# A change to a kernel

A Trainium2 kernel in raw Bass. Each change is traced through the code before it is run; then its result is given, and at the end why.

## The inputs

From the reference program:

~~~python
kernel_name = 'mk_vit_tower_d1_tok_img1024_r4_1e751f'
~~~

The reference program's inputs, by name, type and shape:

~~~text
x: float32 [2, 1, 1024, 256]
L0_tok_W1: float32 [256, 128]
L0_tok_b1: float32 [128]
L0_tok_W2: float32 [128, 1]
L0_tok_b2: float32 [1]
L0_attn_W_kv: float32 [256, 64]
L0_attn_g_kv: float32 [64]
L0_attn_W_kdec: float32 [64, 256]
L0_attn_W_vdec: float32 [64, 256]
L0_attn_W_q: float32 [256, 128]
L0_attn_W_qdec: float32 [128, 256]
L0_attn_W_krope: float32 [256, 512]
L0_attn_W_qrope: float32 [128, 512]
L0_attn_W_o: float32 [256, 256]
L0_ffn_gate_weight: float32 [8, 256]
L0_ffn_gate_up_proj: float32 [8, 512, 256]
L0_ffn_down_proj: float32 [8, 256, 256]
L0_ffn_similarity_matrix: float32 [8, 8]
~~~

## The kernel

This version passes the check below. Parts that the changes do not touch are left out, as marked.

~~~python
from contextlib import ExitStack
import concourse.bass as bass
from concourse import mybir
F32 = mybir.dt.float32
F32R = mybir.dt.float32r
ALU = mybir.AluOpType
ACT = mybir.ActivationFunctionType
AX = mybir.AxisListType
P = 128
B, T, D = 2, 1024, 256
TT = B * T // P
BT = T // P
DC = D // P
HEADS, CON, ROPE = 16, 16, 32
HD = CON + ROPE
J = 4
G = HEADS // J
KVR, QR = 64, 128
E, F = 8, 256
FC = F // P
TOKH = 128
W = 512
# ... lines 23 to 25 left out
class Chain:
    def __init__(self, eng, sem, base=0):
        self.eng, self.sem, self.base, self.n = eng, sem, base, 0
    def did(self, ins):
        self.n += 1
        ins.then_inc(self.sem, 1)
        return ins
    def settle(self):
        self.eng.wait_ge(self.sem, self.base + self.n)
# ... lines 35 to 37 left out
def three(pe, out, stat, mov, first=True, last=True):
    (sh, sl), (mh, ml) = stat, mov
    pe.matmul(out, sh, mh, start=first, stop=False)
    pe.matmul(out, sh, ml, start=False, stop=False)
    return pe.matmul(out, sl, mh, start=False, stop=last)
def prepare(nc, d, k):
    with ExitStack() as ctx:
        def sb(name, shape, dt=F32):
            return ctx.enter_context(nc.sbuf_tensor(name, shape, dt))
        def sem(name):
            return ctx.enter_context(nc.semaphore(name))
# ... lines 49 to 90 left out
        hid_ps, hid_ready, en_ps = sem("hid_ps"), sem("hid_ready"), sem("en_ps")
        diff_ready, exp_ready, var_ready, sd_ready = (sem(n) for n in ("diff_ready", "exp_ready", "var_ready", "sd_ready"))
        xn_ready, turned, hi_ready, lo_ready = (sem(n) for n in ("xn_ready", "turned", "hi_ready", "lo_ready"))
        low_split, const_ready, kv_ps, kv_sq, kv_mean, kv_sd = (sem(n) for n in (
            "low_split", "const_ready", "kv_ps", "kv_sq", "kv_mean", "kv_sd"))
        qc_ps, qc_hi, qc_lo = sem("qc_ps"), sem("qc_hi"), sem("qc_lo")
        kvn_ready, kv_turned, kv_hi, kv_split = sem("kvn_ready"), sem("kv_turned"), sem("kv_hi"), sem("kv_split")
        dve_step, pool_step, mask_in = sem("dve_step"), sem("pool_step"), sem("mask_in")
        with nc.Block() as block:
            @block.sync
            def _(sp):
# ... lines 102 to 106 left out
                sp.dma_start(b2[:], d["b2"].rearrange("(p a) -> p a", a=1).to_broadcast([P, 1])).then_inc(tok_w_in, 16)
# ... lines 108 to 110 left out
                sp.dma_start(gkv[:], d["g_kv"].rearrange("(a r) -> a r", a=1).to_broadcast([P, KVR])).then_inc(low_w_in, 16)
                sp.dma_start(wkr[:], d["W_krope"].rearrange("(c p) n -> p c n", p=P)).then_inc(dec_w_in, 16)
                sp.dma_start(wqx[:, :, 0:J * ROPE], d["W_qrope"].rearrange("p (g n) -> p g n", g=G)).then_inc(dec_w_in, 16)
                sp.dma_start(wqx[:, :, J * ROPE:J * HD], d["W_qdec"].rearrange("p (g n) -> p g n", g=G)).then_inc(dec_w_in, 16)
                for r in range(2):
                    rows = slice(r * KVR, (r + 1) * KVR)
                    sp.dma_start(wkx[rows, :, 0:J * CON], d["W_kdec"].rearrange("p (g n) -> p g n", g=G)).then_inc(dec_w_in, 16)
                    sp.dma_start(wkx[rows, :, J * CON:], d["W_vdec"].rearrange("p (g n) -> p g n", g=G)).then_inc(dec_w_in, 16)
                sp.dma_start(k["cos"][:], d["cos"].rearrange("(t p) r -> p t r", p=P)).then_inc(tab_in, 16)
                sp.dma_start(k["sin"][:], d["sin"].rearrange("(t p) r -> p t r", p=P)).then_inc(tab_in, 16)
                sp.wait_ge(tab_in, 32)
            @block.gpsimd
            def _(pool):
# ... lines 124 to 136 left out
                step.settle()
                pool.tensor_copy(k["ident_r"][:], k["ident"][:])
                pool.tensor_copy(k["mask_qk"][:], mask1[:])
                pool.tensor_copy(k["mask_kq"][:], mask2[:]).then_inc(const_ready, 1)
                pool.wait_ge(low_w_in, 48)
                step.did(pool.tensor_copy(wqh[:], wq[:]))
                step.did(pool.tensor_copy(wkvh[:], wkv[:]))
                step.settle()
                pool.tensor_tensor(wql[:], wq[:], wqh[:].bitcast(F32), ALU.subtract)
                pool.tensor_tensor(wkvl[:], wkv[:], wkvh[:].bitcast(F32), ALU.subtract).then_inc(low_split, 1)
                pool.wait_ge(dec_w_in, 16 * 7)
                for raw, name in ((wkr, "wkr"), (wqx, "wqx"), (wkx, "wkx")):
                    step.did(pool.tensor_copy(k[name + "h"][:], raw[:]))
                step.settle()
                for raw, name in ((wkr, "wkr"), (wqx, "wqx"), (wkx, "wkx")):
# ... lines 152 to 158 stand in the diff
                for i in range(4):
                    t = 4 * n + i
                    last = pe.matmul(ps[2][:, t:t + 1], hid[:, n % 2, i * P:(i + 1) * P], w2[:], start=True, stop=True)
                last.then_inc(en_ps, 1)
            @block.tensor
            def _(pe):
                pe.wait_ge(xT_in, 32)
                pe.wait_ge(tok_w_in, 64)
                for n in range(NW):
                    if n >= 2:
                        pe.wait_ge(hid_ready, n - 1)
                    for c in range(DC):
                        last = pe.matmul(ps[n % 2][:], w1[:, c, :], xT[:, c, n * W:(n + 1) * W],
# ... lines 172 to 177 left out
                for n in range(NW):
                    pe.wait_ge(xn_ready, 4 * n + 4)
                    for c in range(DC):
# ... lines 181 to 186 left out
                        last.then_inc(turned, 1)
                pe.wait_ge(low_split, 1)
                for n in range(NW):
                    pe.wait_ge(lo_ready, DC * n + 2)
                    cols = slice(n * W, (n + 1) * W)
                    for t in range(4 * n, 4 * n + 4):
                        tok = slice(t * P, (t + 1) * P)
# ... lines 194 to 212 left out
            def _(act):
# ... lines 214 to 220 left out
                act.activation(ex[:], de[:], ACT.Exp).then_inc(exp_ready, 1)
# ... lines 222 to 243 left out
            def _(dve):
# ... lines 245 to 251 left out
                dve.tensor_tensor(de[:], en[:], en[:], ALU.subtract).then_inc(diff_ready, 1)
# ... lines 253 to 267 left out
                dve.tensor_scalar(ve[:], mv[:, :, 1], 1e-5, None, ALU.add).then_inc(var_ready, 1)
# ... lines 269 to 271 left out
                for t in range(TT):
                    dve.tensor_scalar(xn[:, t, :], k["h"][:, t, :], mv[:, t, 0:1], rstd[:, t:t + 1],
                                      ALU.subtract, ALU.mult).then_inc(xn_ready, 1)
                for n in range(NW):
                    for c in range(DC):
                        m = n * DC + c
                        dve.wait_ge(hi_ready, m + 1)
                        dve.tensor_tensor(k["xl"][:, c, n * W:(n + 1) * W], ps[4 + m % 4][:],
                                          k["xh"][:, c, n * W:(n + 1) * W].bitcast(F32), ALU.subtract).then_inc(lo_ready, 1)
                for n in range(NW):
                    dve.wait_ge(qc_hi, n + 1)
                    dve.tensor_tensor(k["ql"][:, n * W:(n + 1) * W], ps[n % 2][:],
                                      k["qh"][:, n * W:(n + 1) * W].bitcast(F32), ALU.subtract).then_inc(qc_lo, 1)
# ... lines 285 to 287 left out
                dve.tensor_scalar(kvm[:], kvr[:], 1.0 / KVR, 1e-6, ALU.mult, ALU.add).then_inc(kv_mean, 1)
# ... lines 289 to 295 left out
                step.settle()
                for r in range(2):
                    last = dve.tensor_tensor(kvd[:, :, r * KVR:(r + 1) * KVR], kvn[:],
                                             gkv[:].rearrange("p (a r) -> p a r", a=1).to_broadcast([P, TT, KVR]), ALU.mult)
                last.then_inc(kvn_ready, 1)
                dve.wait_ge(const_ready, 1)
                for n in range(NW):
                    dve.wait_ge(kv_hi, n + 1)
                    dve.scalar_tensor_tensor(out=kvtmp(k, n), in0=kvhi[:, n % 2, :].bitcast(F32), scalar=lowrow[:, 0:1],
                                             in1=ps[4 + n][:], op0=ALU.mult, op1=ALU.add).then_inc(kv_split, 1)
def kvtmp(k, n):
    return k["kv"][:, n * W:(n + 1) * W]
def chunks():
    for t in range(BT):
        for ck in range(t // 4 + 1):
            yield t, ck, min(W, (t + 1) * P - ck * W)
def steps():
    for c in range(BT // 4):
        for kt in range(4 * c + 4):
# ... lines 315 to 322 stand in the diff
            return ctx.enter_context(nc.sbuf_tensor(name, shape, dt))
# ... lines 324 to 340 stand in the diff
        prep = [ctx.enter_context(nc.psum_tensor(f"prep{i}", [P, W], F32)) for i in range(2)]
        mxp = [ctx.enter_context(nc.psum_tensor(f"mxp{i}", [P, W], F32)) for i in range(2)]
        sc = [ctx.enter_context(nc.psum_tensor(f"sc{i}", [P, W], F32)) for i in range(2)]
# ... lines 344 to 572 stand in the diff
            return ctx.enter_context(nc.sbuf_tensor(name, shape, dt))
        def sem(name):
            return ctx.enter_context(nc.semaphore(name))
        att, h, ident = k["att"], k["h"], k["ident"]
        wo = sb("wo", [P, DC, D])
        attT = sb("attT", [P, DC, B * T])
        stats = sb("stats2", [P, TT, 6])
        mv = sb("mv2", [P, TT, 2])
        ve = sb("ve2", [P, TT])
        sd = sb("sd2", [P, TT])
        rstd = sb("rstd2", [P, TT])
        xn = att
        yT = attT
        yh = k["xh"]
        yl = k["xl"]
# ... lines 588 to 599 left out
        S = {n: sb("s_" + n, [P, TT]) for n in ("mx", "sum", "r", "m1", "m2", "c", "w1", "w2", "t")}
        rank = sb("rank", [P, E])
        M = {n: sb("m_" + n, [P, E, E]) for n in ("sim", "ms", "eq", "cd", "map", "id", "t")}
        V = {n: sb("v_" + n, [P, E]) for n in ("pres", "prim", "neg", "bs", "c", "go", "stay")}
# ... lines 604 to 607 left out
        (wo_in, gw_in, at_turned, at_ready, o_ps, h_ready, var_ready, sd_ready, xn_ready, y_turned, y_full, y_hi, y_lo,
         lg_ps, lg_max, ex_ready, pres_ready, pres_ps, cb_ready, w_split, gu_ps, sg_ready, hm_ready,
         hmh_ready, hml_ready, w_hi, dn_ps, acc_done, dve_step, pool_step, out_done, const2) = (sem(n) for n in (
# ... lines 611 to 614 left out
        ex_in = [sem(f"ex_in{u}") for u in range(2)]
        with nc.Block() as block:
            @block.sync
            def _(sp):
                sp.dma_start(wo[:], d["W_o"].rearrange("(c p) n -> p c n", p=P)).then_inc(wo_in, 16)
                sp.dma_start(gw[:], d["gateT"].rearrange("(c p) e -> p c e", p=P)).then_inc(gw_in, 16)
                sp.dma_start(M["sim"][:].rearrange("p a b -> p (a b)"),
                             d["sim"].rearrange("a b -> (a b)").rearrange("(o n) -> o n", o=1).to_broadcast([P, E * E])).then_inc(gw_in, 16)
                with sp.Fori(0, E // 2) as e2:
                    for u in range(2):
                        e = e2 * 2 + u
                        sp.wait_ge(w_split, 1 + e2 * 2 if u == 0 else e2 * 2)
                        sp.dma_start(gu[:, u], d["guT"][bass.ds(e, 1)].rearrange("o (c p) f -> p (o c) f", p=P)).then_inc(ex_in[u], 16)
                        sp.dma_start(dn[:, u], d["dnT"][bass.ds(e, 1)].rearrange("o (c p) f -> p (o c) f", p=P)).then_inc(ex_in[u], 16)
# ... lines 629 to 632 left out
            def _(pool):
                pool.iota(iot[:], pattern=[[-1, E]], base=E, channel_multiplier=0,
                          allow_small_or_imprecise_dtypes=True).then_inc(pool_step, 1)
# ... lines 636 to 648 left out
            def _(pe):
# ... lines 650 to 685 left out
                def up(e2, u, n):
                    it = e2 * (2 * NW) + u * NW + n
                    cols = slice(n * W, (n + 1) * W)
# ... lines 689 to 697 left out
                def down(e2, u, n):
# ... lines 699 to 701 left out
                    for i in range(4):
                        pe.wait_ge(acc_done, 1 + it)
                        tok = slice(i * P, (i + 1) * P)
# ... lines 705 to 715 left out
            def _(act):
# ... lines 717 to 729 left out
                for n in range(NW):
                    for c in range(DC):
                        m = n * DC + c
                        cols = slice(n * W, (n + 1) * W)
# ... lines 734 to 752 left out
            def _(dve):
                step = Chain(dve, dve_step)
                def did(ins):
                    step.did(ins)
                    step.settle()
# ... lines 758 to 774 left out
                for n in range(NW):
                    for c in range(DC):
                        m = n * DC + c
                        cols = slice(n * W, (n + 1) * W)
# ... lines 779 to 786 left out
                did(dve.tensor_reduce(S["mx"][:], lg, AX.X, ALU.max))
# ... lines 788 to 801 left out
                dve.tensor_reduce(V["pres"][:], R["f1"][:].rearrange("p t e -> p e t"), AX.X, ALU.add).then_inc(pres_ready, 1)
# ... lines 803 to 835 left out
                dve.tensor_reduce(R["cb"][:], prod[:], AX.X, ALU.add).then_inc(cb_ready, 1)
                dve.wait_ge(cb_ready, 1)
                head_start(dve, hm_ready, acc_done)
                with dve.Fori(0, E // 2) as e2:
                    for u in range(2):
                        for n in range(NW):
                            it = e2 * (2 * NW) + u * NW + n
                            r = n % 2
                            for fc in range(FC):
                                dve.wait_ge(sg_ready, it * FC + fc + 1)
                                dve.tensor_tensor(hm[:, r, fc, :], sg[:, r, fc, :], ps[2 * fc + 1][:], ALU.mult).then_inc(hm_ready, 1)
                            for fc in range(FC):
                                dve.wait_ge(hmh_ready, it * FC + fc + 1)
                                dve.tensor_tensor(hml[:, r, fc, :], hm[:, r, fc, :], hmh[:, r, fc, :].bitcast(F32), ALU.subtract).then_inc(hml_ready, 1)
                            for i in range(4):
                                t = 4 * n + i
                                dve.wait_ge(dn_ps, 1 + it * 4 + i + 1)
                                last = dve.scalar_tensor_tensor(out=h[:, t, :], in0=ps[4 + i][:, 0:D],
                                                                scalar=R["cb"][:, t, bass.ds(e2 * 2 + u, 1)], in1=h[:, t, :],
                                                                op0=ALU.mult, op1=ALU.add)
                            last.then_inc(acc_done, 1)
def tower(nc, d):
    with ExitStack() as ctx:
        def sb(name, shape, dt=F32):
            return ctx.enter_context(nc.sbuf_tensor(name, shape, dt))
        k = {
            "h": sb("h", [P, TT, D]),
            "cos": sb("cos", [P, BT, ROPE]), "sin": sb("sin", [P, BT, ROPE]),
# ... lines 864 to 870 stand in the diff
                return inner.enter_context(nc.sbuf_tensor(name, shape, dt))
            att = sb("att", [P, TT, D])
            k.update({
                "qh": sbi("qh", [P, B * T], F32R), "ql": sbi("ql", [P, B * T], F32R), "kv": sbi("kv", [P, B * T], F32R),
# ... lines 875 to 888 stand in the diff
            'L0_attn_W_vdec', 'L0_attn_W_q', 'L0_attn_W_qdec', 'L0_attn_W_krope', 'L0_attn_W_qrope', 'L0_attn_W_o']
def kernel(**inputs):
    import numpy as np
    import concourse.bacc as bacc
    from concourse.bass_utils import run_bass_kernel_spmd
    nc = bacc.Bacc("TRN2", target_bir_lowering=False, num_devices=1, dynamic_dma_scratch_size=1024)
    nc.disable_value_cache = True
    x = np.asarray(inputs["x"])
    tokens = x.reshape(B * T, D)
    arrays = {n.split("_", 2)[2]: np.ascontiguousarray(inputs[n]) for n in _WEIGHTS}
    arrays["x"] = np.ascontiguousarray(tokens)
    arrays["xT"] = np.ascontiguousarray(tokens.T)
    arrays["gateT"] = np.ascontiguousarray(np.asarray(inputs["L0_ffn_gate_weight"]).T)
# ... lines 902 to 904 left out
    inv_freq = 1.0 / 10000.0 ** (np.arange(0, ROPE, 2, dtype=np.float32) / ROPE)
    freqs = np.outer(np.arange(T, dtype=np.float32), inv_freq)
    arrays["cos"] = np.cos(np.concatenate([freqs, freqs], -1)).astype(np.float32)
# ... lines 908 to 914 left out
~~~

## The check

Each version is built for the chip and then run in the instruction-level simulator with its race detector on. The run must end, and the outputs must be finite and agree with the reference within bounds. A version can fail by a data race, a semaphore race, a deadlock, NaN or inf, wrong values, a read of memory that it has not written, or a refusal by the build. The simulator fills memory that was never written with NaN and refuses most reads of bytes that still belong to an earlier tile. The race detector takes semaphore waits and drains, with what follows from them, as order. Queue order serves between TensorE's matmuls and transposes, except in the row-tile case below; on another engine it does not order a compute instruction's write after an earlier compute instruction's read, whatever the distance. It also counts as data races, when nothing orders them, two engines on one PSUM bank and 32-partition quadrant, reads included; two matmuls from different row tiles of one tiling mode into one bank and quadrant; and two Pool instructions in which different Q7 cores both read or both write the same 16 partitions, the cores being counted from each operand's start partition. A wait on an engine's compute instruction covers its earlier compute instructions. Most reads of SBUF or PSUM bytes last written under another tensor's name are refused, padding included.

## Change 1, to the kernel above

~~~diff
--- before.py
+++ after.py
@@ -152,7 +152,7 @@
                     pool.tensor_tensor(k[name + "l"][:], raw[:], k[name + "h"][:].bitcast(F32), ALU.subtract)
                 step.did(pool.memset(k["vst"][:], 0.0))
                 step.settle()
-                step.did(pool.memset(k["vst"][:, :, :, CON:CON + 1], 1.0))
+                step.did(pool.memset(k["vst"][:, :, :, :, CON:CON + 1], 1.0))
                 step.settle()
             def energies(pe, n):
                 pe.wait_ge(hid_ready, n + 1)
@@ -315,8 +315,38 @@
             yield c, kt, max(0, kt - 4 * c) * P
 CH = list(chunks())
 ST = list(steps())
-NCH, NST = J * len(CH), len(ST)
-NSU = J * NST
+NC, NS = len(CH), len(ST)
+RAWS = 4
+PROBS = 4
+TILES = ((0, 3), (3, 6), (6, 8), (8, 8))
+def slot(tiles):
+    first_x, x = 2, 0
+    share = {7: 2, 8: 2}
+    where = dict(zip((2, 5, 8), range(*tiles)))
+    for u in range(NS):
+        yield "S", u
+        if u < 2:
+            yield "T", u
+        if u in where:
+            yield "P", where[u]
+        if u >= first_x:
+            for _ in range(share.get(u, 1)):
+                yield "X", x
+                x += 1
+        if u:
+            yield "V", u - 1
+    yield "V", NS - 1
+    yield "M", 0
+    yield "O", 0
+def slots(g, last):
+    for b in range(B):
+        half = g * 2 + b
+        final = last and b == B - 1
+        for j in range(J):
+            more = not (final and j == J - 1)
+            tiles = (0, 0) if final else TILES[j]
+            ev = [e for e in slot(tiles) if more or e[0] not in "TXM"]
+            yield half * J + j, half, j, b, ev
 def attention(nc, k):
     with ExitStack() as ctx:
         def sb(name, shape, dt=F32):
@@ -324,17 +354,17 @@
         def sem(name):
             return ctx.enter_context(nc.semaphore(name))
         SCALE = float(1.0 / (float(HD) ** 0.5))
-        raw = sb("raw", [P, 2, 7 * J * CON])
+        raw = sb("raw", [P, RAWS, 7 * J * CON])
         roc = sb("roc", [P, 2, 2 * J, ROPE])
         ros = sb("ros", [P, 2, 2 * J, ROPE])
         kraw = sb("kraw", [P, 2, J, HD])
-        qd = sb("qd", [P, BT, J, 2, HD])
-        khl = sb("khl", [P, BT, J, 2, HD], F32R)
-        prob = sb("prob", [P, 8, W])
-        mx = sb("mx", [P, J, BT])
-        mcol = sb("mcol", [P, J, BT, 2], F32R)
-        osb = sb("osb", [P, W])
-        rcp = sb("rcp", [P, 4, J])
+        qd = sb("qd", [P, 2, BT, J, 2, HD])
+        khl = sb("khl", [P, 2, BT, J, 2, HD], F32R)
+        prob = sb("prob", [P, PROBS, W])
+        mx = sb("mx", [P, 2, BT])
+        mcol = sb("mcol", [P, 2, BT, 2], F32R)
+        osb = sb("osb", [P, 2 * P])
+        rcp = sb("rcp", [P, BT])
         kst, qa, qb = k["kst"], k["qa"], k["qb"]
         xh, xl, qh, ql, kv, vst, att = (k[n] for n in ("xh", "xl", "qh", "ql", "kv", "vst", "att"))
         ident, ident_r, mask_qk, mask_kq = (k[n] for n in ("ident", "ident_r", "mask_qk", "mask_kq"))
@@ -344,229 +374,266 @@
         acc = ctx.enter_context(nc.psum_tensor("acc", [P, W], F32))
         otr = ctx.enter_context(nc.psum_tensor("otr", [P, W], F32))
         (proj_done, raw_ready, arr_ready, k_turned, q_turned, kst_ready, qa_ready, qb_ready, max_ps, max_taken,
-         mcol_ready, m_turned, mrow_ready, score_ps, exp_done, av_done, scores_done, o_taken, o_turned, att_ready,
-         pool_step, dve_step) = (sem(n) for n in (
+         mcol_ready, m_turned, mrow_ready, score_ps, exp_done, av_done, o_taken, o_turned, att_ready,
+         pool_step, dve_step, o_step) = (sem(n) for n in (
              "proj_done", "raw_ready", "arr_ready", "k_turned", "q_turned", "kst_ready", "qa_ready", "qb_ready",
              "max_ps", "max_taken", "mcol_ready", "m_turned", "mrow_ready", "score_ps", "exp_done", "av_done",
-             "scores_done", "o_taken", "o_turned", "att_ready", "at_pool_step", "at_dve_step"))
+             "o_taken", "o_turned", "att_ready", "at_pool_step", "at_dve_step", "o_step"))
+        def next_half(g, b):
+            return (g, 1) if b == 0 else (g + 1, 0)
         with nc.Block() as block:
             @block.tensor
             def _(pe):
-                def project(g, b, half):
-                    for t in range(BT):
-                        if t == 0:
-                            pe.wait_ge(kst_ready, 1 + 8 * half)
-                        elif t == 1:
-                            pe.wait_ge(qb_ready, 1 + 8 * half)
-                        else:
-                            pe.wait_ge(raw_ready, BT * half + t - 1)
-                        out = prep[t % 2]
-                        tok = slice((b * BT + t) * P, (b * BT + t + 1) * P)
-                        cols = bass.ds(g * J * ROPE, J * ROPE)
-                        for c in range(DC):
-                            three(pe, out[:, 0:J * ROPE], (xh[:, c, tok], xl[:, c, tok]),
-                                  (k["wkrh"][:, c, cols], k["wkrl"][:, c, cols]), c == 0, c == DC - 1)
-                        three(pe, out[:, J * ROPE:J * (ROPE + HD)], (qh[:, tok], ql[:, tok]),
-                              (k["wqxh"][:, bass.ds(g, 1), :], k["wqxl"][:, bass.ds(g, 1), :]))
-                        o = out[:, J * (ROPE + HD):7 * J * CON]
-                        pe.matmul(o, kv[:, tok], k["wkxh"][:, bass.ds(g, 1), :], start=True, stop=False)
-                        pe.matmul(o, kv[:, tok], k["wkxl"][:, bass.ds(g, 1), :], start=False, stop=True).then_inc(proj_done, 1)
-                def turn(half):
-                    pe.wait_ge(raw_ready, BT * half + BT)
-                    for m in range(2 * J):
-                        j, hh = m // 2, m % 2
-                        if j == 0:
-                            pe.wait_ge(arr_ready, 1 + BT * half + 4 * hh + 4)
-                        if m:
-                            pe.wait_ge(kst_ready, 1 + 8 * half + m)
+                def project(g, b, n, t, turned):
+                    if t >= 2:
+                        pe.wait_ge(raw_ready, n * BT + (t - 1))
+                    if turned is not None:
+                        pe.wait_ge(kst_ready, 1 + turned)
+                        pe.wait_ge(qb_ready, 1 + turned)
+                    out = prep[t % 2]
+                    tok = slice((b * BT + t) * P, (b * BT + t + 1) * P)
+                    cols = bass.ds(g * J * ROPE, J * ROPE)
+                    for c in range(DC):
+                        three(pe, out[:, 0:J * ROPE], (xh[:, c, tok], xl[:, c, tok]),
+                              (k["wkrh"][:, c, cols], k["wkrl"][:, c, cols]), c == 0, c == DC - 1)
+                    three(pe, out[:, J * ROPE:J * (ROPE + HD)], (qh[:, tok], ql[:, tok]),
+                          (k["wqxh"][:, bass.ds(g, 1), :], k["wqxl"][:, bass.ds(g, 1), :]))
+                    o = out[:, J * (ROPE + HD):7 * J * CON]
+                    pe.matmul(o, kv[:, tok], k["wkxh"][:, bass.ds(g, 1), :], start=True, stop=False)
+                    pe.matmul(o, kv[:, tok], k["wkxl"][:, bass.ds(g, 1), :], start=False, stop=True).then_inc(proj_done, 1)
+                def turn(hd, j, b, hh, projected):
+                    pe.wait_ge(raw_ready, projected)
+                    pe.wait_ge(kst_ready, 1 + hd * 2 + hh)
+                    for i in range(4):
+                        last = pe.transpose(prep[0][0:2 * HD, i * P:(i + 1) * P],
+                                            khl[:, b, 4 * hh + i, j].rearrange("p a r -> p (a r)").bitcast(F32), ident[:])
+                    last.then_inc(k_turned, 1)
+                    pe.wait_ge(qb_ready, 1 + hd * 2 + hh)
+                    for i in range(4):
+                        last = pe.transpose(prep[1][0:2 * HD, i * P:(i + 1) * P],
+                                            qd[:, b, 4 * hh + i, j].rearrange("p a r -> p (a r)"), ident[:])
+                    last.then_inc(q_turned, 1)
+                def maximum(hd, r, x):
+                    t, ck, w = CH[x]
+                    pe.wait_ge(kst_ready, 1 + hd * 2 + (1 + t // 4))
+                    pe.wait_ge(qb_ready, 1 + hd * 2 + (1 + t // 4))
+                    if x < 2:
+                        pe.wait_ge(mrow_ready, 1 + hd * 2)
+                    else:
+                        pe.wait_ge(max_taken, 1 + hd * NC + (x - 1))
+                    out = mxp[x % 2]
+                    q = slice(t * P, (t + 1) * P)
+                    diagonal = ck == t // 4
+                    keys = kst[0:2 * HD, r, ck * W:ck * W + w]
+                    pe.matmul(out[:, 0:w], qa[0:2 * HD, r, q], keys, start=True, stop=False)
+                    last = pe.matmul(out[:, 0:w], qb[0:2 * HD, r, q], keys, start=False, stop=not diagonal)
+                    if diagonal:
+                        last = pe.matmul(out[:, w - P:w], ident_r[:], mask_qk[:], start=False, stop=True)
+                    last.then_inc(max_ps, 1)
+                def turn_maxima(hd, r):
+                    pe.wait_ge(mcol_ready, hd + 1)
+                    for hh in range(2):
                         for i in range(4):
-                            last = pe.transpose(prep[0][0:2 * HD, i * P:(i + 1) * P],
-                                                khl[:, 4 * hh + i, j].rearrange("p a r -> p (a r)").bitcast(F32), ident[:])
-                        last.then_inc(k_turned, 1)
-                        if m:
-                            pe.wait_ge(qb_ready, 1 + 8 * half + m)
-                        for i in range(4):
-                            last = pe.transpose(prep[1][0:2 * HD, i * P:(i + 1) * P],
-                                                qd[:, 4 * hh + i, j].rearrange("p a r -> p (a r)"), ident[:])
-                        last.then_inc(q_turned, 1)
-                def maxima(half):
-                    for j in range(J):
-                        pe.wait_ge(kst_ready, 1 + 8 * half + 2 * j + 2)
-                        pe.wait_ge(qb_ready, 1 + 8 * half + 2 * j + 2)
-                        for i, (t, ck, w) in enumerate(CH):
-                            x = len(CH) * j + i
-                            pe.wait_ge(max_taken, 1 + NCH * half + max(x - 1, 0))
-                            out = mxp[x % 2]
-                            q = slice(t * P, (t + 1) * P)
-                            diagonal = ck == t // 4
-                            keys = kst[0:2 * HD, j, ck * W:ck * W + w]
-                            pe.matmul(out[:, 0:w], qa[0:2 * HD, j, q], keys, start=True, stop=False)
-                            last = pe.matmul(out[:, 0:w], qb[0:2 * HD, j, q], keys, start=False, stop=not diagonal)
-                            if diagonal:
-                                last = pe.matmul(out[:, w - P:w], ident_r[:], mask_qk[:], start=False, stop=True)
-                            last.then_inc(max_ps, 1)
-                def turn_maxima(half):
-                    pe.wait_ge(mcol_ready, half + 1)
-                    for m in range(2 * J):
-                        j, hh = m // 2, m % 2
-                        pe.wait_ge(mrow_ready, 1 + 8 * half + max(m - 1, 0))
-                        for i in range(4):
-                            last = pe.transpose(mxp[m % 2][0:2, i * P:(i + 1) * P],
-                                                mcol[:, j, 4 * hh + i, :].bitcast(F32), ident[:])
+                            last = pe.transpose(mxp[hh][0:2, i * P:(i + 1) * P],
+                                                mcol[:, r, 4 * hh + i, :].bitcast(F32), ident[:])
                         last.then_inc(m_turned, 1)
-                def score(half, s):
-                    c, kt, lo = ST[s]
-                    for j in range(J):
-                        x = J * s + j
-                        if kt == 0:
-                            pe.wait_ge(mrow_ready, 1 + 8 * half + 2 * j + c + 1)
-                        pe.wait_ge(exp_done, 1 + NSU * half + max(x - 1, 0))
-                        q = slice(c * W + lo, (c + 1) * W)
-                        key = slice(kt * P, (kt + 1) * P)
-                        out = sc[x % 2]
-                        diagonal = kt >= 4 * c
-                        pe.matmul(out[:, lo:W], kst[:, j, key], qa[:, j, q], start=True, stop=False)
-                        last = pe.matmul(out[:, lo:W], kst[0:2 * HD, j, key], qb[0:2 * HD, j, q], start=False, stop=not diagonal)
-                        if diagonal:
-                            last = pe.matmul(out[:, lo:lo + P], ident_r[:], mask_kq[:], start=False, stop=True)
-                        last.then_inc(score_ps, 1)
-                def values(half, s):
-                    c, kt, lo = ST[s]
-                    pe.wait_ge(exp_done, 1 + NSU * half + J * (s + 1))
+                def score(hd, r, u):
+                    c, kt, lo = ST[u]
                     if kt == 0:
-                        pe.wait_ge(o_taken, 1 + 2 * half + c)
-                    for j in range(J):
-                        last = pe.matmul(acc[32 * j:32 * j + 32, lo:W], vst[:, kt, j, :], prob[:, (J * s + j) % 8, lo:W],
-                                         start=(kt == 0), stop=(kt == 4 * c + 3))
+                        pe.wait_ge(mrow_ready, 1 + hd * 2 + (c + 1))
+                    pe.wait_ge(exp_done, 1 + hd * NS + (u - 1) if u else 1 + hd * NS)
+                    q = slice(c * W + lo, (c + 1) * W)
+                    key = slice(kt * P, (kt + 1) * P)
+                    out = sc[u % 2]
+                    diagonal = kt >= 4 * c
+                    pe.matmul(out[:, lo:W], kst[:, r, key], qa[:, r, q], start=True, stop=False)
+                    last = pe.matmul(out[:, lo:W], kst[0:2 * HD, r, key], qb[0:2 * HD, r, q], start=False, stop=not diagonal)
+                    if diagonal:
+                        last = pe.matmul(out[:, lo:lo + P], ident_r[:], mask_kq[:], start=False, stop=True)
+                    last.then_inc(score_ps, 1)
+                def values(hd, j, b, u):
+                    c, kt, lo = ST[u]
+                    pe.wait_ge(exp_done, 1 + hd * NS + (u + 1))
+                    if u == 0:
+                        pe.wait_ge(o_taken, 1 + hd)
+                    for i in range(lo // P, 4):
+                        last = pe.matmul(acc[32 * i:32 * i + 32, c * P:(c + 1) * P], vst[:, b, kt, j, :],
+                                         prob[:, u % PROBS, i * P:(i + 1) * P], start=(kt == 0), stop=(kt == 4 * c + i))
                     last.then_inc(av_done, 1)
-                def turn_outputs(half, c):
-                    pe.wait_ge(o_taken, 1 + 2 * half + c + 1)
-                    pe.wait_ge(att_ready, 1 + 2 * half + c)
-                    for i in range(4):
-                        last = pe.transpose(otr[:, i * P:(i + 1) * P], osb[:, i * P:(i + 1) * P], ident[:])
+                def turn_output(hd):
+                    pe.wait_ge(o_taken, 1 + hd + 1)
+                    pe.wait_ge(att_ready, 1 + hd)
+                    for c in range(2):
+                        last = pe.transpose(otr[:, c * P:(c + 1) * P], osb[:, c * P:(c + 1) * P], ident[:])
                     last.then_inc(o_turned, 1)
+                def group(g, last):
+                    for hd, half, j, b, events in slots(g, last):
+                        ng, nb = next_half(g, b)
+                        nj, tb = (j + 1, b) if j < J - 1 else (0, nb)
+                        before = 0 if last and b == B - 1 else TILES[j][0]
+                        for what, i in events:
+                            if what == "S":
+                                score(hd, j % 2, i)
+                            elif what == "V":
+                                values(hd, j, b, i)
+                            elif what == "T":
+                                if j == J - 1 and i == 0:
+                                    pe.wait_ge(arr_ready, 1 + half * BT + 2 * BT)
+                                turn(hd + 1, nj, tb, i, half * BT + (BT + before))
+                            elif what == "X":
+                                maximum(hd + 1, nj % 2, i)
+                            elif what == "M":
+                                turn_maxima(hd + 1, nj % 2)
+                            elif what == "P":
+                                project(ng, nb, half + 1, i, hd * 2 + 4)
+                            else:
+                                turn_output(hd)
                 head_start(pe, k_turned, q_turned, av_done, o_turned)
-                with pe.Fori(0, G) as g:
-                    for b in range(B):
-                        half = g * 2 + b
-                        project(g, b, half)
-                        turn(half)
-                        maxima(half)
-                        turn_maxima(half)
-                        for s in range(NST):
-                            score(half, s)
-                            if s:
-                                values(half, s - 1)
-                            if s == 5:
-                                turn_outputs(half, 0)
-                        values(half, NST - 1)
-                        turn_outputs(half, 1)
+                for t in range(BT):
+                    project(0, 0, 0, t, None)
+                pe.wait_ge(arr_ready, 1 + BT)
+                for hh in range(2):
+                    turn(0, 0, 0, hh, BT)
+                for x in range(NC):
+                    maximum(0, 0, x)
+                turn_maxima(0, 0)
+                with pe.Fori(0, G - 1) as g:
+                    group(g, False)
+                group(G - 1, True)
             @block.scalar
             def _(act):
-                def raws(half):
-                    for t in range(BT):
-                        act.wait_ge(proj_done, BT * half + t + 1)
-                        act.wait_ge(arr_ready, 1 + BT * half + max(t - 1, 0))
-                        act.activation(raw[:, t % 2, :], prep[t % 2][:, 0:7 * J * CON], ACT.Copy).then_inc(raw_ready, 1)
-                def operands(half):
-                    act.wait_ge(av_done, 1 + NST * half)
-                    for m in range(2 * J):
-                        j, hh = m // 2, m % 2
-                        cols = slice(hh * W, (hh + 1) * W)
-                        act.wait_ge(k_turned, 1 + 8 * half + m + 1)
-                        act.activation(kst[0:2 * HD, j, cols], prep[0][0:2 * HD, :], ACT.Copy).then_inc(kst_ready, 1)
-                        act.wait_ge(q_turned, 1 + 8 * half + m + 1)
-                        act.activation(qa[0:2 * HD, j, cols], prep[1][0:2 * HD, :], ACT.Copy).then_inc(qa_ready, 1)
-                def exps(half):
-                    for s, (c, kt, lo) in enumerate(ST):
-                        act.wait_ge(av_done, 1 + NST * half + max(s - 1, 0))
-                        for j in range(J):
-                            x = J * s + j
-                            act.wait_ge(score_ps, NSU * half + x + 1)
-                            act.activation(prob[:, x % 8, lo:W], sc[x % 2][:, lo:W], ACT.Exp, scale=SCALE).then_inc(exp_done, 1)
+                def take_raw(n, t):
+                    act.wait_ge(proj_done, n * BT + (t + 1))
+                    if not (isinstance(n, int) and n * BT + t < RAWS):
+                        act.wait_ge(arr_ready, 1 + n * BT + (t + 1 - RAWS))
+                    act.activation(raw[:, t % RAWS, :], prep[t % 2][:, 0:7 * J * CON], ACT.Copy).then_inc(raw_ready, 1)
+                def operands(hd, r, hh):
+                    cols = slice(hh * W, (hh + 1) * W)
+                    act.wait_ge(k_turned, 1 + hd * 2 + (hh + 1))
+                    if not (isinstance(hd, int) and hd < 2):
+                        act.wait_ge(av_done, 1 + hd * NS - NS)
+                    act.activation(kst[0:2 * HD, r, cols], prep[0][0:2 * HD, :], ACT.Copy).then_inc(kst_ready, 1)
+                    act.wait_ge(q_turned, 1 + hd * 2 + (hh + 1))
+                    act.activation(qa[0:2 * HD, r, cols], prep[1][0:2 * HD, :], ACT.Copy).then_inc(qa_ready, 1)
+                def exponential(hd, u):
+                    lo = ST[u][2]
+                    act.wait_ge(score_ps, hd * NS + (u + 1))
+                    if not (isinstance(hd, int) and hd * NS + u < PROBS):
+                        act.wait_ge(av_done, 1 + hd * NS + (max(0, u + 1 - PROBS)))
+                    act.activation(prob[:, u % PROBS, lo:W], sc[u % 2][:, lo:W], ACT.Exp, scale=SCALE).then_inc(exp_done, 1)
+                def group(g, last):
+                    for hd, half, j, b, events in slots(g, last):
+                        for what, i in events:
+                            if what == "S":
+                                exponential(hd, i)
+                            elif what == "T":
+                                operands(hd + 1, (j + 1) % 2, i)
+                            elif what == "P":
+                                take_raw(half + 1, i)
                 head_start(act, kst_ready, exp_done)
-                with act.Fori(0, G) as g:
-                    for b in range(B):
-                        half = g * 2 + b
-                        raws(half)
-                        operands(half)
-                        exps(half)
+                for t in range(BT):
+                    take_raw(0, t)
+                for hh in range(2):
+                    operands(0, 0, hh)
+                with act.Fori(0, G - 1) as g:
+                    group(g, False)
+                group(G - 1, True)
             @block.gpsimd
             def _(pool):
-                PSTEP = 2 * BT
+                def arrange(n, b):
+                    PSTEP = 2 * BT
+                    if not (isinstance(n, int) and n < 2):
+                        pool.wait_ge(k_turned, 1 + n * (2 * J) - 2 * J)
+                        pool.wait_ge(q_turned, 1 + n * (2 * J) - 2 * J)
+                        pool.wait_ge(av_done, 1 + n * (NS * J) - NS * J)
+                    for t in range(BT):
+                        u, w = t % 2, t % RAWS
+                        pool.wait_ge(raw_ready, n * BT + (t + 1))
+                        rope = raw[:, w, 0:2 * J * ROPE].rearrange("p (h r) -> p h r", r=ROPE)
+                        cos = k["cos"][:, t:t + 1, :].to_broadcast([P, 2 * J, ROPE])
+                        pool.tensor_tensor(roc[:, u], rope, cos, ALU.mult)
+                        for lo, hi in ((0, ROPE // 2), (ROPE // 2, 0)):
+                            sin = k["sin"][:, t:t + 1, lo:lo + ROPE // 2].to_broadcast([P, 2 * J, ROPE // 2])
+                            pool.tensor_tensor(ros[:, u, :, lo:lo + ROPE // 2], rope[:, :, hi:hi + ROPE // 2], sin, ALU.mult)
+                        q0, k0, v0 = 2 * J * ROPE, 2 * J * ROPE + J * CON, 2 * J * ROPE + 2 * J * CON
+                        for r in range(2):
+                            pool.tensor_copy(qd[:, b, t, :, r, 0:CON], raw[:, w, q0:k0].rearrange("p (h r) -> p h r", r=CON))
+                        keys = raw[:, w, k0:v0].rearrange("p (h r) -> p h r", r=CON)
+                        pool.tensor_copy(kraw[:, u, :, 0:CON], keys)
+                        pool.tensor_copy(khl[:, b, t, :, 0, 0:CON], keys)
+                        pool.tensor_copy(vst[:, b, t, :, 0:CON],
+                                         raw[:, w, v0:].rearrange("p (h r) -> p h r", r=CON)).then_inc(pool_step, 1)
+                        pool.wait_ge(pool_step, n * PSTEP + (2 * t + 1))
+                        for r in range(2):
+                            pool.tensor_tensor(qd[:, b, t, :, r, CON:HD], roc[:, u, J:2 * J], ros[:, u, J:2 * J], ALU.add)
+                        pool.tensor_tensor(kraw[:, u, :, CON:HD], roc[:, u, 0:J], ros[:, u, 0:J], ALU.add)
+                        pool.tensor_tensor(khl[:, b, t, :, 0, CON:HD], roc[:, u, 0:J], ros[:, u, 0:J],
+                                           ALU.add).then_inc(pool_step, 1)
+                        pool.wait_ge(pool_step, n * PSTEP + (2 * t + 2))
+                        pool.tensor_tensor(khl[:, b, t, :, 1, :], kraw[:, u], khl[:, b, t, :, 0, :].bitcast(F32),
+                                           ALU.subtract).then_inc(arr_ready, 1)
                 head_start(pool, arr_ready)
-                with pool.Fori(0, G) as g:
-                    for b in range(B):
-                        half = g * 2 + b
-                        pool.wait_ge(q_turned, 1 + 8 * half)
-                        pool.wait_ge(k_turned, 1 + 8 * half)
-                        pool.wait_ge(av_done, 1 + NST * half)
-                        for t in range(BT):
-                            u = t % 2
-                            pool.wait_ge(raw_ready, BT * half + t + 1)
-                            rope = raw[:, u, 0:2 * J * ROPE].rearrange("p (h r) -> p h r", r=ROPE)
-                            cos = k["cos"][:, t:t + 1, :].to_broadcast([P, 2 * J, ROPE])
-                            pool.tensor_tensor(roc[:, u], rope, cos, ALU.mult)
-                            for lo, hi in ((0, ROPE // 2), (ROPE // 2, 0)):
-                                sin = k["sin"][:, t:t + 1, lo:lo + ROPE // 2].to_broadcast([P, 2 * J, ROPE // 2])
-                                last = pool.tensor_tensor(ros[:, u, :, lo:lo + ROPE // 2], rope[:, :, hi:hi + ROPE // 2], sin, ALU.mult)
-                            q0, k0, v0 = 2 * J * ROPE, 2 * J * ROPE + J * CON, 2 * J * ROPE + 2 * J * CON
-                            for r in range(2):
-                                pool.tensor_copy(qd[:, t, :, r, 0:CON], raw[:, u, q0:k0].rearrange("p (h r) -> p h r", r=CON))
-                            pool.tensor_copy(kraw[:, u, :, 0:CON], raw[:, u, k0:v0].rearrange("p (h r) -> p h r", r=CON))
-                            pool.tensor_copy(khl[:, t, :, 0, 0:CON], raw[:, u, k0:v0].rearrange("p (h r) -> p h r", r=CON))
-                            pool.tensor_copy(vst[:, t, :, 0:CON], raw[:, u, v0:].rearrange("p (h r) -> p h r", r=CON)).then_inc(pool_step, 1)
-                            pool.wait_ge(pool_step, PSTEP * half + 2 * t + 1)
-                            for r in range(2):
-                                pool.tensor_tensor(qd[:, t, :, r, CON:HD], roc[:, u, J:2 * J], ros[:, u, J:2 * J], ALU.add)
-                            pool.tensor_tensor(kraw[:, u, :, CON:HD], roc[:, u, 0:J], ros[:, u, 0:J], ALU.add)
-                            pool.tensor_tensor(khl[:, t, :, 0, CON:HD], roc[:, u, 0:J], ros[:, u, 0:J],
-                                               ALU.add).then_inc(pool_step, 1)
-                            pool.wait_ge(pool_step, PSTEP * half + 2 * t + 2)
-                            pool.tensor_tensor(khl[:, t, :, 1, :], kraw[:, u], khl[:, t, :, 0, :].bitcast(F32),
-                                               ALU.subtract).then_inc(arr_ready, 1)
+                arrange(0, 0)
+                with pool.Fori(0, G - 1) as g:
+                    arrange(g * 2 + 1, 1)
+                    arrange(g * 2 + 2, 0)
+                arrange(2 * G - 1, 1)
             @block.vector
             def _(dve):
-                DSTEP = 2 + 2
+                def low_queries(hd, r, hh):
+                    cols = slice(hh * W, (hh + 1) * W)
+                    dve.wait_ge(qa_ready, hd * 2 + (hh + 1))
+                    dve.tensor_tensor(qb[0:2 * HD, r, cols], prep[1][0:2 * HD, :],
+                                      qa[0:2 * HD, r, cols].bitcast(F32), ALU.subtract).then_inc(qb_ready, 1)
+                def maximum(hd, x):
+                    t, ck, w = CH[x]
+                    dve.wait_ge(max_ps, hd * NC + (x + 1))
+                    dve.tensor_reduce(k["pmax"][:, ck, t:t + 1], mxp[x % 2][:, 0:w], AX.X, ALU.max).then_inc(max_taken, 1)
+                def maxima(hd, r):
+                    dve.wait_ge(max_taken, 1 + hd * NC + NC)
+                    dve.tensor_tensor(mx[:, r], k["pmax"][:, 0, :], k["pmax"][:, 1, :], ALU.max).then_inc(dve_step, 1)
+                    dve.wait_ge(dve_step, hd * 2 + 1)
+                    dve.tensor_scalar(mcol[:, r, :, 0], mx[:, r], -1.0, None, ALU.mult).then_inc(dve_step, 1)
+                    dve.wait_ge(dve_step, hd * 2 + 2)
+                    dve.scalar_tensor_tensor(out=mcol[:, r, :, 1], in0=mx[:, r], scalar=-1.0,
+                                             in1=mcol[:, r, :, 0].bitcast(F32), op0=ALU.mult, op1=ALU.subtract).then_inc(mcol_ready, 1)
+                def max_rows(hd, r):
+                    for hh in range(2):
+                        dve.wait_ge(m_turned, hd * 2 + (hh + 1))
+                        dve.tensor_copy(qa[2 * HD:2 * HD + 2, r, hh * W:(hh + 1) * W], mxp[hh][0:2, :]).then_inc(mrow_ready, 1)
+                def group(g, last):
+                    for hd, half, j, b, events in slots(g, last):
+                        for what, i in events:
+                            if what == "T":
+                                low_queries(hd + 1, (j + 1) % 2, i)
+                            elif what == "X":
+                                maximum(hd + 1, i)
+                            elif what == "M":
+                                maxima(hd + 1, (j + 1) % 2)
+                        dve.wait_ge(av_done, 1 + hd * NS + NS)
+                        dve.wait_ge(o_turned, 1 + hd)
+                        dve.tensor_copy(osb[:], acc[:, 0:2 * P]).then_inc(o_taken, 1)
+                        if ("M", 0) in events:
+                            max_rows(hd + 1, (j + 1) % 2)
+                        dve.wait_ge(o_turned, 1 + hd + 1)
+                        o = otr[:, 0:2 * P].rearrange("p (t r) -> p t r", t=BT)
+                        dve.wait_ge(att_ready, 1 + hd)
+                        dve.reciprocal(rcp[:], o[:, :, CON]).then_inc(o_step, 1)
+                        dve.wait_ge(o_step, hd + 1)
+                        dst = att[:, b * BT:(b + 1) * BT, bass.ds((g * J + j) * CON, CON)]
+                        dve.tensor_tensor(dst, o[:, :, 0:CON],
+                                          rcp[:].rearrange("p (t a) -> p t a", a=1).to_broadcast([P, BT, CON]),
+                                          ALU.mult).then_inc(att_ready, 1)
                 head_start(dve, qb_ready, max_taken, mrow_ready, o_taken, att_ready)
-                with dve.Fori(0, G) as g:
-                    for b in range(B):
-                        half = g * 2 + b
-                        step = Chain(dve, dve_step, DSTEP * half)
-                        for m in range(2 * J):
-                            j, hh = m // 2, m % 2
-                            cols = slice(hh * W, (hh + 1) * W)
-                            dve.wait_ge(qa_ready, 8 * half + m + 1)
-                            dve.tensor_tensor(qb[0:2 * HD, j, cols], prep[1][0:2 * HD, :],
-                                              qa[0:2 * HD, j, cols].bitcast(F32), ALU.subtract).then_inc(qb_ready, 1)
-                        for j in range(J):
-                            for i, (t, ck, w) in enumerate(CH):
-                                x = len(CH) * j + i
-                                dve.wait_ge(max_ps, NCH * half + x + 1)
-                                dve.tensor_reduce(k["pmax"][:, j, ck, t:t + 1], mxp[x % 2][:, 0:w], AX.X, ALU.max).then_inc(max_taken, 1)
-                        dve.wait_ge(max_taken, 1 + NCH * half + NCH)
-                        step.did(dve.tensor_tensor(mx[:], k["pmax"][:, :, 0, :], k["pmax"][:, :, 1, :], ALU.max))
-                        step.settle()
-                        step.did(dve.tensor_scalar(mcol[:, :, :, 0], mx[:], -1.0, None, ALU.mult))
-                        step.settle()
-                        dve.scalar_tensor_tensor(out=mcol[:, :, :, 1], in0=mx[:], scalar=-1.0,
-                                                 in1=mcol[:, :, :, 0].bitcast(F32), op0=ALU.mult, op1=ALU.subtract).then_inc(mcol_ready, 1)
-                        for m in range(2 * J):
-                            j, hh = m // 2, m % 2
-                            dve.wait_ge(m_turned, 8 * half + m + 1)
-                            dve.tensor_copy(qa[2 * HD:2 * HD + 2, j, hh * W:(hh + 1) * W], mxp[m % 2][0:2, :]).then_inc(mrow_ready, 1)
-                        for c in range(2):
-                            dve.wait_ge(av_done, 1 + NST * half + (4, 12)[c])
-                            dve.wait_ge(o_turned, 1 + 2 * half + c)
-                            dve.tensor_copy(osb[:], acc[:]).then_inc(o_taken, 1)
-                            dve.wait_ge(o_turned, 1 + 2 * half + c + 1)
-                            o = otr[:].rearrange("p (i j r) -> p i j r", i=4, j=J)
-                            step.did(dve.reciprocal(rcp[:], o[:, :, :, CON]))
-                            step.settle()
-                            dst = att[:, b * BT + 4 * c:b * BT + 4 * c + 4, bass.ds(g * J * CON, J * CON)]
-                            dve.tensor_tensor(dst.rearrange("p i (j r) -> p i j r", j=J), o[:, :, :, 0:CON],
-                                              rcp[:].rearrange("p i (j a) -> p i j a", a=1).to_broadcast([P, 4, J, CON]),
-                                              ALU.mult).then_inc(att_ready, 1)
+                for hh in range(2):
+                    low_queries(0, 0, hh)
+                for x in range(NC):
+                    maximum(0, x)
+                maxima(0, 0)
+                max_rows(0, 0)
+                with dve.Fori(0, G - 1) as g:
+                    group(g, False)
+                group(G - 1, True)
 def experts(nc, d, k):
     with ExitStack() as ctx:
         def sb(name, shape, dt=F32):
@@ -864,7 +931,7 @@
             "ident": sb("ident", [P, P]), "ident_r": sb("ident_r", [P, P], F32R),
             "mask_qk": sb("mask_qk", [P, P], F32R), "mask_kq": sb("mask_kq", [P, P], F32R),
             "xh": sb("xh", [P, DC, B * T], F32R), "xl": sb("xl", [P, DC, B * T], F32R),
-            "pmax": sb("pmax", [P, J, 2, BT]),
+            "pmax": sb("pmax", [P, 2, BT]),
         }
         with ExitStack() as inner:
             def sbi(name, shape, dt=F32):
@@ -875,14 +942,14 @@
                 "wkrh": sbi("wkrh", [P, DC, HEADS * ROPE], F32R), "wkrl": sbi("wkrl", [P, DC, HEADS * ROPE], F32R),
                 "wqxh": sbi("wqxh", [P, G, J * HD], F32R), "wqxl": sbi("wqxl", [P, G, J * HD], F32R),
                 "wkxh": sbi("wkxh", [P, G, 2 * J * CON], F32R), "wkxl": sbi("wkxl", [P, G, 2 * J * CON], F32R),
-                "vst": sbi("vst", [P, BT, J, 32]),
-                "kst": sbi("kst", [2 * HD + 2, J, T], F32R),
+                "vst": sbi("vst", [P, 2, BT, J, 32]),
+                "kst": sbi("kst", [2 * HD + 2, 2, T], F32R),
                 "att": att,
             })
             k["ones_rows"] = k["kst"][2 * HD:2 * HD + 2, :, :]
             prepare(nc, d, k)
-            k["qa"] = sbi("qa", [2 * HD + 2, J, T], F32R)
-            k["qb"] = sbi("qb", [2 * HD, J, T], F32R)
+            k["qa"] = sbi("qa", [2 * HD + 2, 2, T], F32R)
+            k["qb"] = sbi("qb", [2 * HD, 2, T], F32R)
             attention(nc, k)
         experts(nc, d, k)
 _WEIGHTS = ['L0_tok_W1', 'L0_tok_b1', 'L0_tok_W2', 'L0_tok_b2', 'L0_attn_W_kv', 'L0_attn_g_kv', 'L0_attn_W_kdec',
~~~

### Trace

1. Hunks in order.
   - `prepare`: the memset of the ones column of `vst` gains an index.
   - Module: `NC`, `NS`, `RAWS`, `PROBS`, `TILES`, `slot`, `slots` replace `NCH/NST/NSU`.
   - `attention` buffers: `raw` has 4 slots, `qd/khl` two halves, `prob` 4 slots; `mx/mcol` are kept by head parity; `osb` is 256 wide; `rcp` is `[P, BT]`.
   - Semaphores: `scores_done` goes, `o_step` comes.
   - PE, ACT, Pool and DVE bodies become a pipeline by head: prologue, `Fori(0, G - 1)`, last group.
   - `tower`: `pmax` `[P,2,BT]`, `vst` `[P,2,BT,J,32]`, `kst/qa/qb` two slots.

2. Space per partition in attention. `qd` and `khl` add 12288 each, `raw` 3584, `vst` 4096: 32256. `kst/qa/qb` drop 8192 each, `prob` 8192, `osb` 1024: 33792, plus small drops. It shrinks. During `prepare`, `vst` + `kst` fall by 4096. The memset's free dims are 2, 8, 4, 1, within the four an operand carries.

3. Schedule. `ST` has 4+8 = 12 entries, `CH` 4+8 = 12. X runs u=2..11 with two at u=7 and 8, so x=0..11 exactly. Tiles 0-2, 3-5, 6-7, none: eight per half. J is even, so `j % 2` is head parity.

4. `score`/`exponential`. Score u waits `exp_done` for u-1 completed exps of its head, so `sc[u%2]`, read by exp u-2, is free; u=0 and 1 wait for the previous head's 12. Exp u=4 writes slot 0 after `av_done` 1+12hd+1, the count after values step 0. Exp 0 waits for the whole previous head, whose step 8 held slot 0. At u=11 the wait is for 8 steps, so step 7 in slot 3 is done. Closed.

5. `values` places query tile i of block c in quadrant i, columns c*128. Does c=1's `start` at kt=0 harm c=0? The Trainium skill's PSUM page says `first_mm` clears bits over bank × written quadrants and leaves data. The c=0 groups all finished at u=3 (quadrant i stops at kt=i). c=1 then accumulates kt=0..4+i with nothing restarting the bank. All 128 partitions and columns 0:256 are written before `dve.tensor_copy(osb[:], acc[:, 0:2 * P])`. The matmuls differ in column tile only (K=128), so no row-tile conflict.

6. Output path. DVE copies after `av_done` 1+12hd+12 and `o_turned` 1+hd; PE's next values step 0 waits `o_taken` 1+hd for its own hd, hence the previous copy. Transposes give `otr[token, c*128 + i*32 + r]`; `(t r)` with t=8 gives t=4c+i, the right query tile. r=16 is the sum from the ones column. `rcp` is rewritten only after `att_ready` 1+hd, and read after `o_step` hd+1. `otr` is rewritten only after `att_ready` 1+hd.

7. `prep` banks. In head hd, turn of hd+1 waits `raw_ready` at half*8+8+before: before is 0, 3, 6, 8, exactly the tiles projected already; in the final half it is 0 since none follow. `kst_ready` and `qb_ready` at 1+2(hd+1)+hh free each bank from ACT and DVE. Projection waits both at 1+2hd+4, the count after hd+1's two turns, and for t>=2 also `raw_ready` n*8+t-1, the read of tile t-2. For t=0 or 1 the earlier turn waits already cover raw reads. Closed.

8. `raw`, 4 slots: tile t waits `arr_ready` 1+8n+t-3, the arrange of tile t-4. In the prologue t=4 waits 2, arrange of tile 0. At n=1, t=0 it waits 6, i.e. five arranges through tile 4, same slot. The arrange's last increment follows the `pool_step` waits that cover its earlier raw reads.

9. `khl/qd/vst` halves. `arrange(n, b)` for n=2 waits `k_turned`, `q_turned` 1+8 and `av_done` 1+48: half 0's four heads complete, the previous owner of b=0. For n=1 in the loop the waits fall to 1, met by the head start. Pool covers n=0, 1..6, 7 for G=4. Could PE read early? `turn` for the next half occurs at j=3 with `pe.wait_ge(arr_ready, 1 + half * BT + 2 * BT)`, through half+1. For half 6 that is 65, the final total. `kraw[u]` and `roc/ros[u]` at t are rewritten after tile t-1's `pool_step` waits, which cover t-2.

10. `kst/qa/qb` by parity. For target head h, ACT waits `av_done` 1+12(h-1), so heads through h-2 are complete; values follow their scores. `qb` is written after `qa_ready`, inheriting that. `qa` rows 96:98 are written by `max_rows` after `av_done` of the whole current head, so the same-parity earlier scores are over. Score waits `mrow_ready` 1+2h+c+1. The ones in `kst` rows 96:98 are filled in left-out lines of `prepare`, through an alias whose definition is unchanged.

11. Maxima. X0 and X1 wait `mrow_ready` 1+2h (the previous head's row copies), later x wait for x-2's reduce. `pmax` is now one buffer: could the next head's reduce overwrite it while `maxima` reads? DVE waits `dve_step` 2h+1 directly after that read. `mx` and `mcol` alternate, and the later `m_turned` wait follows `mcol_ready`, covering the last DVE read. `turn_maxima` waits `mcol_ready`, which also covers the DVE reads of both `mxp` banks. The fill of `pmax[:, 1, 0:4]` lies in left-out lines; the diff leaves it alone.

12. Deadlock. PE order at a head end is V11, M, O. DVE runs `maxima` before waiting for V11, copies `osb`, then `max_rows` (M is already issued by PE), then waits O; PE's next S0 needs only `max_rows`. At a head start PE S0, T0, S1, T1 matches ACT exp0, operands, exp1, operands, with DVE `low_queries` following. T at j=3 waits Pool, which needs only raws taken in j=0..2 and av of earlier halves. Last head: T, X, M are filtered alike on every engine, and `("M", 0) in events` skips `max_rows`. Closed.

13. Counts and races: each semaphore has one incrementing engine in the printed lines and grows monotonically; `av_done` reaches 1+384. `dve_step` gains 2 per head and `o_step` 1, as the waits assume. Expressions such as `1 + hd * NS - NS` are never negative at run time (least value 1).

14. Weighing: no fault was found on the printed lines. The riskiest new access is the single `pmax` buffer and the two parity slots of `kst/qa`, closed by `dve.wait_ge(dve_step, hd * 2 + 1)` and `act.wait_ge(av_done, 1 + hd * NS - NS)`. Residual risk sits in the unprinted `prepare` lines that fill the reshaped buffers. The forecast is a pass.

Verdict before the run: it passes the check (chance of passing: 84 in 100).

### Result

The version passed the check.

## Why change 1 passed

A near version deadlocked:

~~~text
DeadlockException: Deadlock detected!
simulate(): machine quiescent with 17 timeline(s) still parked — deadlock:
  core 0 I-11654: parked on SemWait { wait: SyncWait { sync_type: semaphore, id: 134, ant_name: Some("raw_ready"), wait_mode: sem_ge_imm, wait_value: Some(67), wait_reg: None }, receive_overhead_ns: 12 }
  core 0 I-15652: parked on SemWait { wait: SyncWait { sync_type: semaphore, id: 136, ant_name: Some("k_turned"), wait_mode: sem_ge_imm, wait_value: Some(62), wait_reg: None }, receive_overhead_ns: 4 }
[cut]
~~~

From that version to this one:

~~~diff
--- before.py
+++ after.py
@@ -471,4 +471,5 @@
                         ng, nb = next_half(g, b)
                         nj, tb = (j + 1, b) if j < J - 1 else (0, nb)
+                        before = 0 if last and b == B - 1 else TILES[j][0]
                         for what, i in events:
                             if what == "S":
@@ -479,5 +480,5 @@
                                 if j == J - 1 and i == 0:
                                     pe.wait_ge(arr_ready, 1 + half * BT + 2 * BT)
-                                turn(hd + 1, nj, tb, i, half * BT + (BT + TILES[j][0]))
+                                turn(hd + 1, nj, tb, i, half * BT + (BT + before))
                             elif what == "X":
                                 maximum(hd + 1, nj % 2, i)
~~~

The easiest place to break was the last half's `turn` wait on `raw_ready`, fed by the pipelined projections. `before = 0 if last and b == B - 1 else TILES[j][0]` keeps it right.

`slots` gives the final half `tiles = (0, 0)`, so no tile is projected there. ACT's `take_raw` increments `raw_ready` 64 times in all, 8 tiles for each of 8 halves.

The near version passed `half * BT + (BT + TILES[j][0])`. With half 7 and j=1 that is 56 + 8 + 3 = 67, the value in the message, which 64 increments cannot reach. At j=0 it asked for 64 and went through. ACT's parked `k_turned` wait fits: `1 + hd * 2 + (hh + 1)` is 62 for head 30 and hh=0, whose `turn` PE issues during head 29, j=1 of the last half. So PE never turned head 30, and the engines waiting on it parked. The corrected line asks for 64 throughout the last half and keeps 0, 3, 6 and 8 elsewhere, where those tiles really have been projected.

The rule is the code's own count: a wait must not exceed the increments ever issued.

On a chip. No chip run of this version is shown, and a pass in the simulator leaves that open.

The trace in hindsight. The forecast was right. Step 7 decided it: it gave 0, 3, 6, 8 and the final half's 0, the very line the near version lacked. Step 14 ranked `pmax` and the parity slots as riskier; both closures hold in the code.

Step 12 has two false claims. "PE's next S0 needs only `max_rows`": `score` also waits `exp_done` 1 + 12hd, already met through the last `values`. "needs only raws taken in j=0..2 and av of earlier halves": `arrange` also waits `k_turned` and `q_turned` at 1 + 8n - 8, met by earlier halves' turns. Neither creates a cycle.

Steps 10 and 11 rested on left-out fills of `kst` rows and `pmax`; the pass settles both for the simulator.

To carry over. When projections are pipelined into the previous half's slots, recount the last half, where none are issued. Every wait derived from the steady-state schedule must stay within the total that the producer ever increments.
